# A change to a kernel

A Trainium2 kernel in raw Bass. Each change is traced through the code before it is run; then its result is given, and at the end why.

## The inputs

The reference program's inputs, by name, type and shape:

~~~text
x: float32 [2, 256, 64, 64]
L0_conv_w_qkv: float32 [768, 256]
L0_conv_w_proj: float32 [256, 256]
L1_conv_g_w: float32 [256, 256]
L1_conv_g_b: float32 [256]
L1_conv_theta_w: float32 [64, 64]
L1_conv_theta_b: float32 [64]
L1_conv_phi_w: float32 [64, 192]
L1_conv_phi_b: float32 [64]
L1_conv_W_w: float32 [256, 256]
L1_conv_W_b: float32 [256]
L1_conv_bn_gamma: float32 [256]
L1_conv_bn_beta: float32 [256]
L1_conv_bn_mean: float32 [256]
L1_conv_bn_var: float32 [256]
~~~

## The kernel

This version passes the check below. Parts that the changes do not touch are left out, as marked.

~~~python
from collections import namedtuple
from contextlib import ExitStack
import concourse.bass as bass
from concourse import mybir
ALU = mybir.AluOpType
ACT = mybir.ActivationFunctionType
AX = mybir.AxisListType
F32 = mybir.dt.float32
F16 = mybir.dt.float16
BF16 = mybir.dt.bfloat16
I32 = mybir.dt.int32
B, C, H, W = 2, 256, 64, 64
N = H * W
CT = C // 128
HEADS, D = 8, 32
G = 4
NG = HEADS // G
CH = 512
NC = N // CH
JT = N // 128
CM = C // 4
M = N // 4
MT = M // 128
LP = G * CH // 128
EPS = 1e-5
QS = 16.0
MW = 1024.0
MW1 = 256.0
SCORE1 = 1.0 / (QS * QS)
PS = 1024.0
WS = 256.0
YS = 1.0 / (QS * WS)
LIMIT = 60.0
SCORE = 1.0 / (QS * QS * float(D) ** 0.5)
GROUP = 3
RING = 24
SUM_D = [2, 6, 9, 13, 16, 20, 23, 27]
SUM_V = [j for j in range(JT) if j not in SUM_D]
ADDS = len(SUM_V) - 1
UNITS = NC * JT * G
GROUPS = -(-UNITS // GROUP)
def group_size(k):
    return min(GROUP, UNITS - k * GROUP)
def exps_through(c, j):
    return ((c * JT + j) * G + G - 1) // GROUP + 1
def adds_through(j):
    return max(1, sum(1 for t in SUM_V if t <= j) - 1)
def halves_by(k):
    if k == GROUPS - 1:
        return 2 * NC * JT
    halves = min(k * GROUP // 2, 2 * (min((k + 1) * GROUP, UNITS) // G))
    return halves - (halves % (2 * JT) in (1, 2 * JT - 1))
BY_DMA = [3, 4, 5, 6]
BY_PE = [c for c in range(NC) if c not in BY_DMA]
BUFFERS = range(4)
TERMS = [(0, 0), (0, 1), (1, 0)]
SIDES = [("g", c, k) for c in range(NC) for k in range(CT)] + [("gt", m, 0) for m in range(MT)]
SIDES.insert(16, ("turn", 0, 0))
TURNED = SIDES.index(("turn", 0, 0))
FIRST = 3
SIDES_AT = [[] for _ in range(JT)]
for _s in range(FIRST, len(SIDES)):
    SIDES_AT[(_s - FIRST) * (JT - 1) // (len(SIDES) - FIRST)].append(_s)
assert SUM_V[:2] == [0, 1] and RING % GROUP == 0 and RING % G == 0
Part = namedtuple("Part", "tensor tensor_end scalar vector vector_end gpsimd sync sems signals")
KB = 1024
def conv_seq(nc, x, wqkv, wproj, gw, tw, pw, ww, vectors, biases, out, r_dram, r1_dram):
    x_v = x.rearrange("b (t p) n -> b p t n", p=128)
    out_v = out.rearrange("b (t p) n -> b p t n", p=128)
    with ExitStack() as root:
        used = {}
        def unique(name):
            used[name] = used.get(name, 0) + 1
            return name if used[name] == 1 else f"{name}_{used[name]}"
        def sb(ctx, name, shape, dt=F32):
            return ctx.enter_context(nc.sbuf_tensor(unique(name), shape, dt))
        def sem(ctx, name):
            return ctx.enter_context(nc.semaphore(unique(name)))
        scores6 = root.enter_context(nc.psum_tensor("scores6", [128, 6 * CH], F32))
        bank = [scores6[:, i * 3 * CH:(i + 1) * 3 * CH] for i in range(2)]
        psOL = root.enter_context(nc.psum_tensor("psOL", [128, 2 * CH], F32))
        psO, psL = psOL[:, 0:CH], psOL[:, CH:2 * CH]
        def slot(i):
            return scores6[:, (i % 6) * CH:(i % 6 + 1) * CH]
        wq = [sb(root, f"wq_{n}", [128, CT, 3 * C], F16) for n in ("hi", "lo")]
        wp_sb = sb(root, "wp_sb", [128, CT, C])
        cw = [sb(root, f"cw_{n}", [128, CT, CM + CM + C], F16) for n in ("hi", "lo")]
        col = sb(root, "col", [128, CT, 8])
        tb_sb = sb(root, "tb_sb", [CM, 2])
        sA = sb(root, "sA", [128, CT, 4])
        ident = sb(root, "ident", [128, 128])
        ones = sb(root, "ones", [128, D])
        spread = sb(root, "spread", [64, 128])
        X = sb(root, "X", [128, CT, N])
        O = sb(root, "O", [128, CT, N])
        heads = sb(root, "heads", [128, 128], BF16)
        worst = sb(root, "worst", [1, B * NG + 1])
        safe = sb(root, "safe", [1, 1], I32)
        L = sb(root, "L", [128, CH])
        Ls = sb(root, "Ls", [128, NG, NC, LP])
        bound = sb(root, "bound", [128, 4])
        arena = sb(root, "arena", [128, 32 * KB])
        def view(at, shape, dt=F32):
            size = 4 if dt == F32 else 2
            flat = arena[:, at // 4:(at + size * shape[0] * shape[1] * shape[2]) // 4]
            flat = flat if dt == F32 else flat.bitcast(dt)
            return flat.rearrange("p (a b c) -> p a b c", b=shape[1], c=shape[2])
        SECOND_AT = 48 * KB
        RING_AT = 56 * KB
        LATE = 82 * KB
        SUMS_AT = RING_AT + 2 * KB * RING
        KS = view(0, (1, G, N), F16)[:, 0]
        QS2 = [view(32 * KB + 4 * KB * k, (1, G, CH), F16)[:, 0] for k in range(2)]
        V = view(40 * KB, (1, JT, G * D))[:, 0]
        Xl = view(RING_AT, (1, CT, N), F16)[:, 0]
        sq = [view(RING_AT + 16 * KB + 2 * KB * k, (1, 2, CH), BF16)[:, 0] for k in range(2)]
        most = view(RING_AT + 20 * KB, (1, 2, CH), BF16)[:, 0]
        top = view(RING_AT + 22 * KB, (1, 1, CH), BF16)[:, 0, 0]
        staged = [view(RING_AT + 24 * KB + 4 * KB * k, (2, 2, CH), F16) for k in range(2)]
        Xh = view(RING_AT + 32 * KB, (1, CT, N), F16)[:, 0]
        P = view(RING_AT, (1, RING, CH))[:, 0]
        acc = [view(SUMS_AT + 8 * KB * k, (1, G, CH))[:, 0] for k in range(2)]
        accD = view(SUMS_AT + 16 * KB, (1, G, CH))[:, 0]
        wq32 = view(SUMS_AT, (1, CT, 3 * C))[:, 0]
        cw32 = view(SUMS_AT + 8 * KB, (1, CT, CM + CM + C))[:, 0]
        q_dram = nc.dram_tensor("q_parts", (2, 128, N), F16, kind="Internal").ap()
        tw_sb, pw_sb, gw_sb = cw32[:, 0, 0:CM], cw32[:, :, CM:2 * CM], cw32[:, :, 2 * CM:]
        s_wq = sem(root, "s_wq")
        s_wqs = sem(root, "s_wqs")
        s_w = sem(root, "s_w")
        s_zero = sem(root, "s_zero")
        s_sp = sem(root, "s_sp")
        s_id = sem(root, "s_id")
        s_hd = sem(root, "s_hd")
        s_cw = sem(root, "s_cw")
        s_sq0 = sem(root, "s_sq0")
        s_bn = sem(root, "s_bn")
        s_clean = sem(root, "s_clean")
        s_past = sem(root, "s_past")
        s_x = [sem(root, f"s_x{c}") for c in range(NC)]
        loads = [(wp_sb[:], wproj.rearrange("(t p) o -> p t o", p=128)),
                 (gw_sb, gw.rearrange("(t p) o -> p t o", p=128)),
                 (col[:, :, 0:6], vectors.rearrange("(t p) k -> p t k", p=128)),
                 (tb_sb[:], biases)]
        small = [(tw_sb[0:CM, :], tw), (pw_sb[CM:128, 0, :], pw[0:128 - CM, :]),
                 (pw_sb[:, 1, :], pw[128 - CM:, :])]
        LOADED = 16 * (len(loads) + len(small))
        SPREAD = 2 + 16 * 2 * G
        once = [s_wq, s_wqs, s_w, s_zero, s_sp, s_id, s_hd, s_cw, s_sq0, s_bn, s_clean, s_past] + s_x
        def load_x(sp, b, c):
            cs = slice(c * CH, (c + 1) * CH)
            sp.dma_start(X[:, :, cs], x_v[b, :, :, cs]).then_inc(s_x[c], 16)
        def end_phase(sems):
            with nc.Block() as block:
                @block.gpsimd
                def _(pool):
                    for s in sems[0::5]:
                        pool.sem_clear(s)
                @block.vector
                def _(dve):
                    for s in sems[1::5]:
                        dve.sem_clear(s)
                @block.scalar
                def _(act):
                    for s in sems[2::5]:
                        act.sem_clear(s)
                @block.tensor
                def _(pe):
                    for s in sems[3::5]:
                        pe.sem_clear(s)
                @block.sync
                def _(sp):
                    for s in sems[4::5]:
                        sp.sem_clear(s)
        def keep_busy(bank, times):
            for _ in range(times):
                nc.tensor.matmul(bank, wq[0][:, 0, 0:128], wq[0][:, 0, 0:CH], start=True, stop=True)
        def sync_setup(sp):
            sp.dma_start(wq32, wqkv.rearrange("(t p) o -> p t o", p=128)).then_inc(s_wq, 16)
            for c in range(3):
                load_x(sp, 0, c)
            for dst, src in loads:
                sp.dma_start(dst, src).then_inc(s_w, 16)
            sp.wait_ge(s_zero, 2)
            for dst, src in small:
                sp.dma_start(dst, src).then_inc(s_w, 16)
            for c in range(3, NC):
                load_x(sp, 0, c)
            sp.wait_ge(s_sp, 2)
            for r in range(2 * G):
                g, h = divmod(r, G)
                sp.dma_start(spread[32 * g + h:32 * g + h + 1, h * D:(h + 1) * D], ones[0:1, :]).then_inc(s_sp, 16)
        def gpsimd_setup(pool):
            nc.gpsimd.memset(ident[:], 0.0).then_inc(s_id, 1)
            pool.wait_ge(s_id, 1)
            nc.gpsimd.affine_select(out=ident[:], in_=ident[:], compare_op=ALU.not_equal, fill=1.0,
                                    base=0, pattern=[[-1, 128]], channel_multiplier=1).then_inc(s_id, 1)
        def vector_setup(dve):
            nc.vector.memset(cw32[:, :, 0:CM], 0.0).then_inc(s_zero, 1)
            nc.vector.memset(pw_sb[:, 0, :], 0.0).then_inc(s_zero, 1)
            nc.vector.memset(ones[:], 1.0).then_inc(s_sp, 1)
            nc.vector.memset(spread[:], 0.0).then_inc(s_sp, 1)
            nc.vector.memset(heads[:], 0.0).then_inc(s_hd, 1)
            dve.wait_ge(s_hd, 1)
            for h in range(G):
                last = nc.vector.memset(heads[h * D:(h + 1) * D, h * D:(h + 1) * D], 1.0)
            last.then_inc(s_hd, 1)
            dve.wait_ge(s_wqs, 1)
            nc.vector.scalar_tensor_tensor(out=wq[1][:], in0=wq32, scalar=WS, in1=wq[0][:],
                                           op0=ALU.mult, op1=ALU.subtract).then_inc(s_wqs, 1)
        def scalar_setup(act):
            act.wait_ge(s_wq, 16)
            nc.scalar.activation(wq[0][:], wq32, ACT.Copy, scale=WS).then_inc(s_wqs, 1)
        def scalar_weights(act):
            act.wait_ge(s_w, LOADED)
            nc.scalar.activation(cw[0][:], cw32, ACT.Copy, scale=WS).then_inc(s_cw, 1)
        def scalar_deviation(act):
            act.wait_ge(s_bn, 2)
            nc.scalar.activation(sA[:, :, 0], sA[:, :, 1], ACT.Sqrt).then_inc(s_sq0, 1)
        def vector_weights(dve):
            dve.wait_ge(s_w, LOADED)
            nc.vector.tensor_scalar(sA[:, :, 0], col[:, :, 5], EPS, None, ALU.add).then_inc(s_bn, 1)
            dve.wait_ge(s_bn, 1)
            nc.vector.reciprocal(sA[:, :, 1], sA[:, :, 0]).then_inc(s_bn, 1)
            dve.wait_ge(s_cw, 1)
            nc.vector.scalar_tensor_tensor(out=cw[1][:], in0=cw32, scalar=WS, in1=cw[0][:],
                                           op0=ALU.mult, op1=ALU.subtract).then_inc(s_cw, 1)
        def vector_deviation(dve):
            dve.wait_ge(s_sq0, 1)
            nc.vector.tensor_tensor(sA[:, :, 1], sA[:, :, 0], col[:, :, 2], ALU.mult).then_inc(s_bn, 1)
            nc.vector.tensor_tensor(col[:, :, 6], col[:, :, 1], col[:, :, 4], ALU.subtract).then_inc(s_bn, 1)
            dve.wait_ge(s_bn, 4)
            nc.vector.tensor_tensor(col[:, :, 7], col[:, :, 6], sA[:, :, 1], ALU.mult).then_inc(s_bn, 1)
            dve.wait_ge(s_bn, 5)
            nc.vector.tensor_tensor(sA[:, :, 2], col[:, :, 7], col[:, :, 3], ALU.add).then_inc(s_bn, 1)
            nc.vector.tensor_scalar(sA[:, :, 3], sA[:, :, 1], 1.0 / (PS * QS), None, ALU.mult).then_inc(s_bn, 1)
            dve.wait_ge(s_bn, 7)
        def projection(g):
            s_mm = sem(root, f"s_mm_{g}")
            s_ev = sem(root, f"s_ev_{g}")
            s_hi = sem(root, f"s_hi_{g}")
            s_xh = sem(root, f"s_xh_{g}")
            s_xl = sem(root, f"s_xl_{g}")
            s_sq = sem(root, f"s_sqr_{g}")
            s_nx = sem(root, f"s_nx_{g}")
            s_vm = sem(root, f"s_vm_{g}")
            s_ve = sem(root, f"s_ve_{g}")
            s_st = [sem(root, f"s_stacked{k}_{g}") for k in range(2)]
            def stacked(c):
                return 16 * (1 + 6 * G + (1 + 3 * G) * (c // 2))
            def both_units(c):
                return scores6[:, 3 * c % 6 * CH:(3 * c % 6 + 2) * CH].rearrange("p (k n) -> p k n", n=CH)
            def tensor(pe, between):
                def unit(c, k):
                    w = 3 * c + k
                    if w >= 6:
# ... lines 257 to 287 left out
            def scalar(act, loaded, room, q_free):
                def high(c):
                    cs = slice(c * CH, (c + 1) * CH)
                    if loaded:
                        act.wait_ge(s_x[c], loaded)
                    nc.scalar.activation(Xh[:, :, cs], X[:, :, cs], ACT.Copy, scale=QS).then_inc(s_xh, 1)
# ... lines 294 to 296 left out
                for c in range(NC):
# ... lines 298 to 302 left out
                    if c >= 2:
                        act.wait_ge(s_st[c % 2], stacked(c - 2))
                    nc.scalar.activation(staged[c % 2][:, :, 0, :], both_units(c), ACT.Copy, scale=1.0 / WS
                                         ).then_inc(s_hi, 1)
# ... lines 307 to 314 left out
                def largest(c):
                    dve.wait_ge(s_sq, c + 1)
                    if c >= 2:
                        dve.wait_ge(s_nx, c - 1)
                    nc.vector.tensor_tensor(most, most if c >= 2 else sq[0], sq[c % 2], ALU.max).then_inc(s_nx, 1)
                def low(c):
                    cs = slice(c * CH, (c + 1) * CH)
                    dve.wait_ge(s_xh, c + 1)
                    nc.vector.scalar_tensor_tensor(out=Xl[:, :, cs], in0=X[:, :, cs], scalar=QS, in1=Xh[:, :, cs],
                                                   op0=ALU.mult, op1=ALU.subtract).then_inc(s_xl, 1)
# ... lines 325 to 339 left out
            def sync(sp):
                for c in range(NC):
                    cs = slice(c * CH, (c + 1) * CH)
                    sp.wait_ge(s_ev, c + 1)
                    for h in range(G):
                        heads_rows = slice(h * D, (h + 1) * D)
                        for r, part in enumerate((0, 0, 1)):
                            sp.dma_start(KS[r * D:(r + 1) * D, h, cs], staged[c % 2][heads_rows, 1, part, :]
                                         ).then_inc(s_st[c % 2], 16)
                        if c < 2:
                            for r, part in enumerate((0, 1, 0)):
                                sp.dma_start(QS2[c][r * D:(r + 1) * D, h, :], staged[c][heads_rows, 0, part, :]
                                             ).then_inc(s_st[c], 16)
                    sp.dma_start(q_dram[:, :, cs].rearrange("s p n -> p s n"), staged[c % 2][:, 0, :, :]
                                 ).then_inc(s_st[c % 2], 16)
            sems = [s_mm, s_ev, s_hi, s_xh, s_xl, s_sq, s_nx, s_vm, s_ve] + s_st
            signals = dict(ev=s_ev, ve=s_ve, nx=s_nx, st=s_st, stacked=stacked)
            return Part(tensor, None, scalar, vector, None, None, sync, sems, signals)
        def attention(g, ready_for, ahead):
            s_ev, s_ve, s_nx, s_st, stacked = (ready_for.signals[n] for n in ("ev", "ve", "nx", "st", "stacked"))
            s_dma = [sem(root, f"s_dma{k}_{g}") for k in range(2)]
            s_ready = sem(root, f"s_ready_{g}")
# ... lines 362 to 374 left out
            def both(c):
                return (psO, psL)[c % 2]
            def sums_of_acc(pe, c):
                pe.wait_ge(s_add, (c + 1) * ADDS)
                for h in range(G):
                    last = nc.tensor.matmul(both(c)[h * D:(h + 1) * D, :], ones[:], acc[c % 2][:, h, :],
                                            start=False, stop=True)
                last.then_inc(s_sum, 1)
            def sums_of_dma(pe, c):
                pe.wait_ge(s_o_free, c + 1)
                for k in range(2):
                    pe.wait_ge(s_dma[k], 16 * len(SUM_D) * (c + 1))
                for h in range(G):
                    last = nc.tensor.matmul(both(c)[h * D:(h + 1) * D, :], ones[:], accD[:, h, :],
                                            start=True, stop=False)
                last.then_inc(s_sum, 1)
            def tensor(pe, free):
                def scores(k):
                    for i in range(group_size(k)):
                        n, h = divmod(k * GROUP + i, G)
                        c, j = divmod(n, JT)
                        if h == 0 and c == 0 and j % 4 == 0:
                            pe.wait_ge(s_st[j // 4 % 2], stacked(j // 4))
                        if h == 0 and j == 0 and c == 1:
                            pe.wait_ge(s_st[1], stacked(1))
                        if h == 0 and j == 0 and c >= 2:
                            pe.wait_ge(s_q[c % 2], 48 * (c // 2))
# ... lines 402 to 453 left out
            def tensor_end(pe):
                sums_of_dma(pe, NC - 1)
                sums_of_acc(pe, NC - 1)
            def slot_free(act, m):
                c, j = divmod(m, JT)
                act.wait_ge(s_pv, m + 1)
                if j in SUM_D:
                    for k in range(2):
                        act.wait_ge(s_dma[k], 16 * (c * len(SUM_D) + SUM_D.index(j) + 1))
                else:
                    act.wait_ge(s_add, c * ADDS + adds_through(j))
            def room(act):
                for m in range(NC * JT - RING // G, NC * JT - RING // G + 2):
                    slot_free(act, m)
            def scalar(act):
                for k in range(GROUPS):
# ... lines 470 to 473 left out
                    if u == 12:
                        for c in (NC - 2, NC - 1):
                            act.wait_ge(s_st[c % 2], stacked(c))
                    for m in range(u, u + size):
                        if m % G == 0 and m >= RING:
# ... lines 479 to 482 left out
            def output_out(dve, c):
                dve.wait_ge(s_pv, (c + 1) * JT)
                nc.vector.tensor_copy(O[:, g, c * CH:(c + 1) * CH], both(c)).then_inc(s_o_free, 1)
            def sums_out(dve, c):
                dve.wait_ge(s_sum, (c + 1) * 2)
                if c:
                    dve.wait_ge(s_out, 16 * c)
                elif ahead:
                    dve.wait_ge(ahead.signals["out"], 16 * NC)
                nc.vector.tensor_copy(L[:], both(c)).then_inc(s_l_free, 1)
            def vector(dve, at, room):
# ... lines 494 to 525 left out
            def vector_end(dve):
                sums_out(dve, NC - 1)
            def gpsimd(pool, clean):
                for c in range(NC):
# ... lines 530 to 532 left out
                    for i, j in enumerate(SUM_D):
                        for k in range(2):
# ... lines 535 to 538 left out
                            if i == 0:
                                if c:
                                    pool.wait_ge(s_sum, c * 2 - 1)
                                elif ahead:
                                    pool.wait_ge(ahead.signals["sum"], NC * 2 - 1)
                                nc.gpsimd.dma_start(dst, src).then_inc(s_dma[k], 16)
                            else:
# ... lines 546 to 550 left out
            def sync(sp, b, following=None):
                for c in range(NC):
                    if c == NC - 1:
                        sp.wait_ge(s_r, 16 * (NC - 1))
                    if c == NC - 1 and following:
                        sp.wait_ge(s_ready, GROUPS)
                        following(sp)
                    sp.wait_ge(s_l_free, c + 1)
                    sp.dma_start(Ls[:, g, c:c + 1, :], L[0:128:D, :]).then_inc(s_out, 16)
                    if c + 2 < NC:
                        cs = slice((c + 2) * CH, (c + 3) * CH)
                        sp.wait_ge(s_ready, exps_through(c, JT - 1))
                        sp.wait_ge(s_st[c % 2], stacked(c + 2))
                        for r, part in enumerate((0, 1, 0)):
                            sp.dma_start(QS2[c % 2][r * D:(r + 1) * D, :, :],
                                         q_dram[part, :, cs].rearrange("(h d) n -> d h n", d=D)
                                         ).then_inc(s_q[c % 2], 16)
                    if c < NC - 1:
                        sp.wait_ge(s_inv, c + 1)
                        sp.dma_start(r_dram[b, g * G:(g + 1) * G, c * CH:(c + 1) * CH], Ls[:, g, c:c + 1, :]
                                     ).then_inc(s_r, 16)
            sems = [s_ready, s_exp, s_pv, s_add, s_sum, s_o_free, s_l_free, s_out, s_inv, s_r, s_b, s_tr] + s_dma + s_q
            signals = dict(out=s_out, sum=s_sum, ready=s_ready, exp=s_exp, l_free=s_l_free, r=s_r, room=room)
            return Part(tensor, tensor_end, scalar, vector, vector_end, gpsimd, sync, sems, signals)
        def second_layer(behind, homes):
            R1 = view(0, (1, 1, N))[:, 0, 0]
# ... lines 577 to 595 left out
            TA = view(LATE, (1, 1, N), F16)[:, 0, 0]
            TB = view(LATE + 8 * KB, (1, 1, N), F16)[:, 0, 0]
            PA = view(LATE + 16 * KB, (1, 1, M), F16)[:, 0, 0]
            PB = view(LATE + 18 * KB, (1, 1, M), F16)[:, 0, 0]
# ... lines 600 to 646 left out
            ROWS = [0, 1, NC - 1, NC]
            q = CH // 4
            SZ = [3, 3, 2]
            NE = len(SZ)
            HALF = JT // 2
            def rows_of(c):
                return 0 if c < ROWS[1] else 1 if c < ROWS[2] else 2
            def two_banks(i):
                k = (i + 1) % 3
                return scores6[:, k * 2 * CH:(k + 1) * 2 * CH]
            def spread_to(c):
                return psOL if c else scores6[:, 4 * CH:6 * CH]
            def side_bank(s):
                return (psO, psL)[s % 2]
            def gpsimd(pool, b, clean):
                if b is not None:
                    pool.wait_ge(behind.signals["sum"], NC * 2)
                nc.gpsimd.memset(TB[CM:128, :].bitcast(F32), 0.0).then_inc(s_pad, 1)
                nc.gpsimd.memset(PB[CM:128, :].bitcast(F32), 0.0).then_inc(s_pad, 1)
# ... lines 666 to 680 left out
            def tensor(pe, b, between):
                def broadcast(c):
                    pe.wait_ge(s_rc[rows_of(c)], 16 * NG)
                    if c:
                        pe.wait_ge(s_norm, BY_PE[BY_PE.index(c) - 1] + 1)
                    if c == 1 and between:
                        pe.wait_ge(behind.signals["l_free"], NC)
                    for g in range(NG):
                        rows = slice(32 * g, 32 * g + G)
                        last = nc.tensor.matmul(spread_to(c)[:, g * CH:(g + 1) * CH], spread[rows, :],
                                                Rr[rows, c * CH:(c + 1) * CH], start=True, stop=True)
                    last.then_inc(s_bc, 1)
                def project(c, t):
                    u = CT * c + t
                    pe.wait_ge(s_norm, c + 1)
                    if u >= 4:
                        pe.wait_ge(s_ev, u - 3)
                    for k in range(CT):
                        last = nc.tensor.matmul(slot(u % 4), wp_sb[:, k, t * 128:(t + 1) * 128],
                                                O[:, k, c * CH:(c + 1) * CH], start=(k == 0), stop=(k == CT - 1))
                    last.then_inc(s_mm, 1)
                def theta_phi(c):
                    pe.wait_ge(s_yl, CT * c + CT)
                    if c >= 2:
                        pe.wait_ge(s_th, c - 1)
                        pe.wait_ge(s_pool, c - 1)
                    terms = [(w[:, t, 0:2 * CM], y[:, t, c * CH:(c + 1) * CH]) for t in range(CT)
                             for w, y in ((cw[0], Yh), (cw[1], Yh), (cw[0], Yl))]
                    for n, (w, y) in enumerate(terms):
                        last = nc.tensor.matmul(slot(4 + c % 2), w, y, start=(n == 0), stop=(n == len(terms) - 1))
                    last.then_inc(s_tp, 1)
# ... lines 712 to 736 left out
                if between:
                    pe.wait_ge(behind.signals["exp"], GROUPS)
                broadcast(0)
                if between:
# ... lines 741 to 743 left out
                for c in range(NC):
                    if c + 1 in BY_PE:
                        broadcast(c + 1)
                    for t in range(CT):
                        project(c, t)
                    if c:
                        theta_phi(c - 1)
# ... lines 751 to 779 left out
                def scores(c, p, k):
                    o = NE * p + k
                    for r in range(SZ[k]):
                        m = slice((3 * k + r) * 128, (3 * k + r + 1) * 128)
                        dst = bank[o % 2][:, r * CH:(r + 1) * CH]
                        nc.tensor.matmul(dst, PA[:, m], TA[:, bass.ds(c * CH, CH)], start=True, stop=False)
                        last = nc.tensor.matmul(dst, PB[:, m], TB[:, bass.ds(c * CH, CH)],
                                                start=False, stop=True)
                    last.then_inc(s_s, 1)
# ... lines 789 to 800 left out
                def step(c, p, go_on):
                    for k in range(NE):
                        if go_on:
                            pe.wait_ge(s_e, c * NE + k + 2)
                            scores(c + 1, 1 - p, k)
                        if k >= 1:
                            output(c, p, k - 1)
# ... lines 808 to 828 left out
                def high(u):
                    c, t = divmod(u, CT)
                    act.wait_ge(s_ev, u + 1)
                    nc.scalar.activation(Yh[:, t, c * CH:(c + 1) * CH], X[:, t, c * CH:(c + 1) * CH],
                                         ACT.Copy, scale=QS).then_inc(s_yh, 1)
                def theta(c):
                    act.wait_ge(s_tp, c + 1)
                    if c >= 2:
                        act.wait_ge(s_lo, c - 1)
                    nc.scalar.activation(th[:, c % 2, :], slot(4 + c % 2)[0:CM, :], ACT.Identity,
                                         bias=tb_sb[:, 0:1], scale=YS).then_inc(s_th, 1)
                def theta_high(c):
                    act.wait_ge(s_th, c + 1)
                    for rows in (TA, TB):
                        nc.scalar.activation(rows[0:CM, c * CH:(c + 1) * CH], th[:, c % 2, :], ACT.Copy,
                                             scale=QS).then_inc(s_hi, 1)
                def phi_high(k):
                    ks = slice(k * M // 2, (k + 1) * M // 2)
                    act.wait_ge(s_ph, (k + 1) * NC // 2)
                    for rows in (slice(0, CM), slice(CM, 128)):
                        nc.scalar.activation(PA[rows, ks], ph[:, ks], ACT.Copy, scale=QS).then_inc(s_pa, 1)
# ... lines 850 to 864 left out
                def exp_of(i):
                    act.wait_ge(s_mb, i + 1)
                    if i >= 2:
                        act.wait_ge(s_e0, i - 1)
                    nc.scalar.activation(junk[:, i % 2, :], two_banks(i), ACT.Exp, bias=stat[:, 0, i:i + 1],
                                         scale=SCORE1, accum_out=l1[:, i:i + 1]).then_inc(s_e0, 1)
# ... lines 871 to 911 left out
                def normalise(c):
                    cs = slice(c * CH, (c + 1) * CH)
                    if c in BY_PE:
                        dve.wait_ge(s_bc, BY_PE.index(c) + 1)
                        inverse = spread_to(c).rearrange("p (g n) -> p g n", n=CH)
                    else:
                        turn, k = divmod(BY_DMA.index(c), len(BUFFERS))
                        dve.wait_ge(s_rb[k], 16 * NG * (turn + 1))
                        inverse = Rb[k]
                    nc.vector.tensor_tensor(O[:, :, cs], O[:, :, cs], inverse, ALU.mult).then_inc(s_norm, 1)
                def residual(u):
                    c, t = divmod(u, CT)
                    cs = slice(c * CH, (c + 1) * CH)
                    dve.wait_ge(s_mm, u + 1)
                    nc.vector.tensor_tensor(X[:, t, cs], X[:, t, cs], slot(u % 4), ALU.add).then_inc(s_ev, 1)
                def low(u):
                    c, t = divmod(u, CT)
                    cs = slice(c * CH, (c + 1) * CH)
                    dve.wait_ge(s_yh, u + 1)
                    nc.vector.scalar_tensor_tensor(out=Yl[:, t, cs], in0=X[:, t, cs], scalar=QS,
                                                   in1=Yh[:, t, cs], op0=ALU.mult, op1=ALU.subtract
                                                   ).then_inc(s_yl, 1)
                def largest(dst, src):
                    return nc.vector.tensor_reduce(
                        dst.rearrange("p (a b) -> p a b", b=W // 2),
                        src.rearrange("p (a u b v) -> p a b u v", u=2, v=2, b=W // 2), AX.XY, ALU.max)
                def phi_pool(c):
                    dve.wait_ge(s_tp, c + 1)
                    largest(keys[:, c % 2, :], slot(4 + c % 2)[CM:128, :]).then_inc(s_pool, 1)
                def phi(c):
                    dve.wait_ge(s_pool, c + 1)
                    nc.vector.tensor_scalar(ph[:, c * q:(c + 1) * q], keys[:, c % 2, :], YS, tb_sb[:, 1:2],
                                            ALU.mult, ALU.add).then_inc(s_ph, 1)
                def phi_low(k):
                    ks = slice(k * M // 2, (k + 1) * M // 2)
                    dve.wait_ge(s_pa, 2 * k + 1)
                    nc.vector.scalar_tensor_tensor(out=PB[0:CM, ks], in0=ph[:, ks], scalar=QS, in1=PA[0:CM, ks],
                                                   op0=ALU.mult, op1=ALU.subtract).then_inc(s_pb, 1)
                def theta_low(c):
                    cs = slice(c * CH, (c + 1) * CH)
                    dve.wait_ge(s_hi, 2 * c + 1)
                    nc.vector.scalar_tensor_tensor(out=TA[CM:128, cs], in0=th[:, c % 2, :], scalar=QS,
                                                   in1=TA[0:CM, cs], op0=ALU.mult, op1=ALU.subtract
                                                   ).then_inc(s_lo, 1)
# ... lines 956 to 969 left out
                def values_of(s):
                    kind, x, k = SIDES[s]
                    if kind == "g":
                        dve.wait_ge(s_free, s + 1)
                        nc.vector.tensor_scalar(Gp[:, k, x * q:(x + 1) * q], pooled[:, s % 2, :], YS,
                                                col[:, k, 0:1], ALU.mult, ALU.add).then_inc(s_gp, 1)
# ... lines 976 to 1013 left out
                side_out(2)
                values_of(2)
                for i in range(JT):
                    for s in SIDES_AT[i]:
                        side_out(s)
                    dve.wait_ge(s_s0, i + 1)
                    nc.vector.tensor_reduce(mx[:, i:i + 1], two_banks(i), AX.X, ALU.max).then_inc(s_mx, 1)
                    for s in SIDES_AT[i]:
                        values_of(s)
                dve.wait_ge(s_e0, JT)
                nc.vector.reciprocal(stat[:, 1, :], l1[:]).then_inc(s_n, 1)
                dve.wait_ge(s_tr, 1)
                nc.vector.tensor_copy(m16T[:, 1, :], psL[0:HALF, 0:128]).then_inc(s_t, 1)
                dve.wait_ge(s_tr, 2)
                nc.vector.tensor_copy(sumT[:], psO[0:JT, 0:128]).then_inc(s_t, 1)
                def lows(c, p):
                    for k in range(NE):
                        ms = slice(3 * k, 3 * k + SZ[k])
                        dve.wait_ge(s_h, c * NE + k + 1)
                        nc.vector.scalar_tensor_tensor(
                            out=Pl[:, p, ms, :], in0=P32[:, p, ms, :], scalar=PS, in1=Ph[:, p, ms, :],
                            op0=ALU.mult, op1=ALU.subtract).then_inc(s_l, 1)
                if b == 0:
                    vector_deviation(dve)
                lows(0, 0)
                dve.wait_ge(s_r1, 32)
                lows(1, 1)
                results(dve, 0)
                with dve.Fori(0, NC // 2 - 1) as i:
                    lows(2 * i + 2, 0)
                    results(dve, 2 * i + 1)
                    lows(2 * i + 3, 1)
                    results(dve, 2 * i + 2)
            def vector_end(dve):
                results(dve, NC - 1)
            def spread_rows(sp, dram, n):
                c, k = BY_DMA[n], n % len(BUFFERS)
                cs = slice(c * CH, (c + 1) * CH)
                for g in range(NG):
                    sp.dma_start(Rb[k][:, g, :], r_dram[dram, g * G:(g + 1) * G, cs].unsqueeze(1)
                                 .broadcast_to([G, D, CH])).then_inc(s_rb[k], 16)
            def sync(sp, b, dram, following):
                def rows(k):
                    cs = slice(ROWS[k] * CH, ROWS[k + 1] * CH)
                    for g in range(NG):
                        sp.dma_start(Rr[32 * g:32 * g + G, cs], r_dram[dram, g * G:(g + 1) * G, cs]).then_inc(s_rc[k], 16)
                if b is not None:
                    sp.wait_ge(behind.signals["l_free"], NC)
                for n in BUFFERS:
                    spread_rows(sp, dram, n)
                sp.wait_ge(s_rec, 1)
                for g in range(NG):
                    sp.dma_start(r_dram[dram, g * G:(g + 1) * G, N - CH:N], Ls[:, g, NC - 1, :]).then_inc(s_back, 16)
                sp.wait_ge(s_back, 16 * NG)
                rows(2)
                for n in range(len(BUFFERS), len(BY_DMA)):
                    sp.wait_ge(s_norm, BY_DMA[n - len(BUFFERS)] + 1)
                    spread_rows(sp, dram, n)
                sp.dma_start(ww_sb, ww.rearrange("(t p) o -> p t o", p=128)).then_inc(s_ww, 16)
                sp.wait_ge(s_ww, 16)
                sp.wait_ge(s_free, TURNED + 1)
                sp.dma_start(TB[CM:CM + 1, 0:N // 2], m16T[:, 0, :]).then_inc(s_row, 16)
                sp.wait_ge(s_t, 1)
                sp.dma_start(TB[CM:CM + 1, N // 2:N], m16T[:, 1, :]).then_inc(s_row, 16)
                sp.wait_ge(s_t, 2)
                sp.dma_start(r1_dram[dram, 0:1, :].rearrange("a (i n) -> (a i) n", n=128), sumT).then_inc(s_r1, 16)
                sp.wait_ge(s_r1, 16)
                sp.dma_start(R1, r1_dram[dram, 0:1, :].broadcast_to([128, N])).then_inc(s_r1, 16)
                sp.wait_ge(s_row, 32)
                for c in range(NC):
                    for t in range(CT):
                        sp.wait_ge(s_res, c * 2 + t + 1)
                        sp.dma_start(out_v[dram, :, t, c * CH:(c + 1) * CH], res[:, t, :]).then_inc(s_st, 16)
                    if following is not None:
                        load_x(sp, following, c)
                sp.wait_ge(s_st, 16 * (CT * NC + 1))
            def rows_ahead(sp, dram):
                for k in range(2):
                    cs = slice(ROWS[k] * CH, ROWS[k + 1] * CH)
                    for g in range(NG):
                        sp.dma_start(Rr[32 * g:32 * g + G, cs], r_dram[dram, g * G:(g + 1) * G, cs]).then_inc(s_rc[k], 16)
            sems = [s_ww, s_back, s_rec, s_bc, s_norm, s_mm, s_ev, s_yh, s_yl, s_pad, s_tp, s_th, s_hi, s_lo, s_pool, s_ph,
                    s_pa, s_pb, s_side, s_free, s_gp, s_gh, s_s0, s_mx, s_m16, s_mb, s_e0, s_n, s_tr, s_t, s_row, s_r1,
                    s_s, s_e, s_h, s_l, s_y, s_yf, s_res, s_st] + s_rc + s_rb
            signals = dict(rows=rows_ahead, yf=s_yf, st=s_st)
            return Part(tensor, None, scalar, vector, vector_end, gpsimd, sync, sems, signals)
        project = [projection(g) for g in range(NG)]
        attend = []
        for g in range(NG):
            attend.append(attention(g, project[g], attend[-1] if attend else None))
        layer1 = second_layer(attend[-1], [a.signals["out"] for a in attend])
        first_sems = [s for p in project + attend for s in p.sems]
        def clean_first(pool):
            for s in first_sems:
                pool.sem_clear(s)
            pool.sem_inc(s_clean, 1)
        def clean_second(pool):
            for s in layer1.sems:
                pool.sem_clear(s)
            pool.sem_inc(s_clean, 1)
        CLEAN = 2
        with nc.Block() as block:
            @block.tensor
            def _(pe):
                pe.wait_ge(s_hd, 2)
                pe.wait_ge(s_wqs, 2)
                for b in range(B):
                    if b:
                        pe.wait_ge(s_clean, CLEAN * b - 1)
                        pe.sem_inc(s_past, 1)
                    project[0].tensor(pe, None)
                    attend[0].tensor(pe, (layer1.signals["yf"], CT * NC + 2) if b else None)
                    project[1].tensor(pe, attend[0].tensor_end)
                    attend[1].tensor(pe, (attend[0].signals["l_free"], NC))
                    if b:
                        pe.wait_ge(s_clean, CLEAN * b)
                        pe.sem_inc(s_past, 1)
                    layer1.tensor(pe, b, attend[1].tensor_end)
            @block.scalar
            def _(act):
                scalar_setup(act)
                for b in range(B):
                    if b:
                        act.wait_ge(s_clean, CLEAN * b - 1)
                        act.sem_inc(s_past, 1)
                    project[0].scalar(act, 16 * (b + 1), None, (layer1.signals["yf"], CT * NC + 2) if b else None)
                    if b == 0:
                        scalar_weights(act)
                    attend[0].scalar(act)
                    project[1].scalar(act, None, attend[0].signals["room"], None)
                    attend[1].scalar(act)
                    if b:
                        act.wait_ge(s_clean, CLEAN * b)
                        act.sem_inc(s_past, 1)
                    layer1.scalar(act, b)
            @block.vector
            def _(dve):
                vector_setup(dve)
                for b in range(B):
                    if b:
                        dve.wait_ge(s_clean, CLEAN * b - 1)
                        dve.sem_inc(s_past, 1)
                    project[0].vector(dve, layer1.vector_end if b else None)
                    if b == 0:
                        vector_weights(dve)
                    attend[0].vector(dve, NG * b, (layer1.signals["st"], 16 * (CT * NC + 1)) if b else None)
                    project[1].vector(dve, attend[0].vector_end)
                    attend[1].vector(dve, NG * b + 1, None)
                    if b:
                        dve.wait_ge(s_clean, CLEAN * b)
                        dve.sem_inc(s_past, 1)
                    layer1.vector(dve, b, attend[1].vector_end)
                layer1.vector_end(dve)
                nc.vector.tensor_reduce(worst[:, B * NG:B * NG + 1], worst[:, 0:B * NG], AX.X, ALU.max).then_inc(s_bn, 1)
                dve.wait_ge(s_bn, 8)
                nc.vector.tensor_scalar(safe[:], worst[:, B * NG:B * NG + 1], (LIMIT / SCORE) ** 2, None, ALU.is_le
                                        ).then_inc(s_bn, 1)
                dve.wait_ge(s_bn, 9)
            @block.gpsimd
            def _(pool):
                gpsimd_setup(pool)
                for b in range(B):
                    attend[0].gpsimd(pool, clean_second if b else None)
                    attend[1].gpsimd(pool, None)
                    layer1.gpsimd(pool, b, clean_first if b + 1 < B else None)
            @block.sync
            def _(sp):
                sync_setup(sp)
                for b in range(B):
                    if b:
                        sp.wait_ge(s_clean, CLEAN * b - 1)
                        sp.sem_inc(s_past, 1)
                    project[0].sync(sp)
                    attend[0].sync(sp, b)
                    if b:
                        sp.wait_ge(s_clean, CLEAN * b)
                        sp.sem_inc(s_past, 1)
                    project[1].sync(sp)
                    attend[1].sync(sp, b, lambda sp: layer1.signals["rows"](sp, b))
                    layer1.sync(sp, b, b, b + 1 if b + 1 < B else None)
        end_phase(once + first_sems + layer1.sems)
        def general(b):
            with ExitStack():
                for g in range(NG):
                    with nc.Block() as block:
                        @block.tensor
                        def _(pe):
                            project[g].tensor(pe, None)
                        @block.scalar
                        def _(act):
                            project[g].scalar(act, 16 if g == 0 else None, None, None)
                        @block.vector
                        def _(dve):
                            project[g].vector(dve, None)
                        @block.sync
                        def _(sp):
                            if g == 0:
                                for c in range(NC):
                                    load_x(sp, b, c)
                            project[g].sync(sp)
                    end_phase(project[g].sems + s_x)
                    with ExitStack() as c2:
                        Qst = view(RING_AT, (1, 1, N), F16)[:, 0, 0]
                        Kst = view(RING_AT + 8 * KB, (1, 1, N), F16)[:, 0, 0]
                        Pg = view(RING_AT + 16 * KB, (1, 2, CH))[:, 0]
                        rec = view(RING_AT + 20 * KB, (1, 1, CH))[:, 0, 0]
                        mp = view(RING_AT + 22 * KB, (1, JT, 2))[:, 0]
                        mcol = view(RING_AT + 23 * KB, (1, 1, JT))[:, 0, 0]
                        mrow = view(RING_AT + 23 * KB + 128, (1, 1, 128), F16)[0:JT, 0, 0]
                        one = view(RING_AT + 23 * KB + 512, (1, 1, JT))[:, 0, 0]
                        s_st = sem(c2, "s_gst")
                        s_set = sem(c2, "s_gset")
                        s_s = sem(c2, "s_gs")
                        s_m = sem(c2, "s_gm")
                        s_t = sem(c2, "s_gt")
                        s_p = sem(c2, "s_gp")
                        s_o = sem(c2, "s_go")
                        s_rec = sem(c2, "s_grec")
                        for h in range(G):
                            rows = slice(h * D, (h + 1) * D)
                            with nc.Block() as block:
                                @block.gpsimd
                                def _(pool):
                                    pool.sem_inc(s_m, 1)
                                @block.vector
                                def _(dve):
                                    nc.vector.memset(Qst[96:128, :], 0.0)
                                    nc.vector.memset(Kst[96:128, :], 0.0).then_inc(s_set, 1)
                                    dve.wait_ge(s_set, 1)
                                    nc.vector.memset(Kst[96:97, :], MW)
                                    nc.vector.memset(L[:], 1.0)
                                    nc.vector.memset(Ls[:, g, NC - 1, :], 1.0)
                                    nc.vector.memset(one, 1.0).then_inc(s_set, 1)
                                    with dve.Fori(0, JT) as it:
                                        for k in range(2):
                                            dve.wait_ge(s_s, it * 2 + k + 1)
                                            nc.vector.tensor_reduce(mp[:, bass.ds(it, 1), k], scores6[:, 0:4 * CH],
                                                                    AX.X, ALU.max).then_inc(s_m, 1)
                                    dve.wait_ge(s_m, 2 * JT + 1)
                                    nc.vector.tensor_reduce(mcol[:, :], mp, AX.X, ALU.max).then_inc(s_t, 1)
                                @block.tensor
                                def _(pe):
                                    pe.wait_ge(s_set, 2)
                                    pe.wait_ge(s_st, 16 * 5)
                                    with pe.Fori(0, JT) as it:
                                        for k in range(2):
                                            pe.wait_ge(s_m, it * 2 + k + 1)
                                            for c in range(4):
                                                last = nc.tensor.matmul(
                                                    scores6[:, c * CH:(c + 1) * CH], Qst[0:96, bass.ds(it * 128, 128)],
                                                    Kst[0:96, (4 * k + c) * CH:(4 * k + c + 1) * CH], start=True, stop=True)
                                            last.then_inc(s_s, 1)
                                    pe.wait_ge(s_t, 1)
                                    nc.tensor.transpose(psL[0:JT, 0:128], mcol[:, :], ident[:, :]).then_inc(s_t, 1)
                                @block.scalar
                                def _(act):
                                    act.wait_ge(s_t, 2)
                                    nc.scalar.mul(mrow[:, :], psL[0:JT, 0:128], -1.0 / MW).then_inc(s_t, 1)
                                @block.sync
                                def _(sp):
                                    for r, part in enumerate((0, 1, 0)):
                                        sp.dma_start(Qst[r * D:(r + 1) * D, :], q_dram[part, rows, :]).then_inc(s_st, 16)
                                    sp.dma_start(Kst[0:3 * D, :], KS[0:3 * D, h, :]).then_inc(s_st, 16)
                                    sp.wait_ge(s_set, 2)
                                    sp.dma_start(r_dram[b, g * G + h, :].rearrange("(p n) -> p n", p=128), one
                                                 ).then_inc(s_st, 16)
                                    sp.wait_ge(s_t, 3)
                                    sp.dma_start(Qst[96:97, :], mrow[:, :]).then_inc(s_st, 16)
                                    sp.wait_ge(s_st, 16 * 6)
                            end_phase([s_st, s_set, s_s, s_m, s_t])
                            with nc.Block() as block:
                                @block.gpsimd
                                def _(pool):
                                    pool.sem_inc(s_t, 2)
                                    pool.sem_inc(s_p, 2)
                                @block.tensor
                                def _(pe):
                                    with pe.Fori(0, NC) as c:
                                        for j in range(JT):
                                            pe.wait_ge(s_p, c * JT + j + 1)
                                            nc.tensor.matmul(scores6[:, (j % 2) * CH:(j % 2 + 1) * CH],
                                                             Kst[:, j * 128:(j + 1) * 128],
                                                             Qst[:, bass.ds(c * CH, CH)], start=True, stop=True
                                                             ).then_inc(s_s, 1)
                                            pe.wait_ge(s_p, c * JT + j + 3)
                                            if j == 0:
                                                pe.wait_ge(s_o, c + 1)
                                            nc.tensor.matmul(psO[rows, :], V[:, j, rows], Pg[:, j % 2, :],
                                                             start=(j == 0), stop=(j == JT - 1))
                                            nc.tensor.matmul(psL[rows, :], ones[:], Pg[:, j % 2, :],
                                                             start=(j == 0), stop=(j == JT - 1)).then_inc(s_t, 1)
                                @block.scalar
                                def _(act):
                                    with act.Fori(0, NC) as c:
                                        for j in range(JT):
                                            act.wait_ge(s_s, c * JT + j + 1)
                                            act.wait_ge(s_t, c * JT + j + 1)
                                            nc.scalar.activation(Pg[:, j % 2, :], scores6[:, (j % 2) * CH:(j % 2 + 1) * CH],
                                                                 ACT.Exp, scale=SCORE).then_inc(s_p, 1)
                                @block.vector
                                def _(dve):
                                    dve.sem_inc(s_o, 1)
                                    with dve.Fori(0, NC) as c:
                                        dve.wait_ge(s_t, (c + 1) * JT + 2)
                                        nc.vector.reciprocal(rec[rows, :], psL[rows, :]).then_inc(s_rec, 1)
                                        dve.wait_ge(s_rec, c + 1)
                                        nc.vector.tensor_tensor(O[rows, g, bass.ds(c * CH, CH)], psO[rows, :], rec[rows, :],
                                                                ALU.mult).then_inc(s_o, 1)
                                    dve.wait_ge(s_o, NC + 1)
                            end_phase([s_s, s_t, s_p, s_o, s_rec])
                with nc.Block() as block:
                    @block.tensor
                    def _(pe):
                        layer1.tensor(pe, None, None)
                    @block.scalar
                    def _(act):
                        layer1.scalar(act, None)
                    @block.vector
                    def _(dve):
                        layer1.vector(dve, None, None)
                        layer1.vector_end(dve)
                    @block.gpsimd
                    def _(pool):
                        layer1.gpsimd(pool, None, None)
                    @block.sync
                    def _(sp):
                        layer1.signals["rows"](sp, b)
                        for n in range(NG):
                            sp.dma_start(Ls[:, n, NC - 1, :], L[0:128:D, :]).then_inc(attend[n].signals["out"], 16)
                        layer1.sync(sp, None, b, None)
                end_phase(layer1.sems + [a.signals["out"] for a in attend])
        known_safe = nc.values_load(safe[0:1, 0:1], min_val=0, max_val=1)
        with nc.If(known_safe < 1):
            with nc.Fori(0, B) as b:
                general(b)
def kernel(**inputs):
    import numpy as _np
    import concourse.bacc as _bacc
    from concourse import mybir as _mybir
    from concourse.bass_utils import run_bass_kernel_spmd as _run
    def stacked(*names):
        return _np.stack([_np.asarray(inputs[f"L1_conv_{name}"]) for name in names], axis=1)
    weights = [_np.asarray(inputs[name]).T for name in (
        "L0_conv_w_qkv", "L0_conv_w_proj", "L1_conv_g_w", "L1_conv_theta_w", "L1_conv_phi_w", "L1_conv_W_w")]
    laid_out = [_np.asarray(inputs["x"]).reshape(B, C, N)] + weights + [
        stacked("g_b", "W_b", "bn_gamma", "bn_beta", "bn_mean", "bn_var"), stacked("theta_b", "phi_b")]
    nc = _bacc.Bacc("TRN2", target_bir_lowering=False, num_devices=1)
    arrays, args = {}, []
    for name, a in zip(("x", "w_qkv", "w_proj", "g_w", "theta_w", "phi_w", "W_w", "vectors", "biases"), laid_out):
        a = _np.ascontiguousarray(a)
        arrays[f"in_{name}"] = a
        args.append(nc.dram_tensor(f"in_{name}", a.shape, _mybir.dt.from_np(a.dtype), kind="ExternalInput").ap())
    args.append(nc.dram_tensor("out", (B, C, N), _mybir.dt.float32, kind="ExternalOutput").ap())
    args.append(nc.dram_tensor("att_inv", (B, HEADS, N), _mybir.dt.float32, kind="Internal").ap())
    args.append(nc.dram_tensor("pool_inv", (B, 1, N), _mybir.dt.float32, kind="Internal").ap())
    conv_seq(nc, *args)
    r = _run(nc, [arrays], core_ids=[0])
    return r.results[0]["out"].reshape(B, C, H, W)
~~~

## The check

Each version is built for the chip and then run in the instruction-level simulator with its race detector on. The run must end, and the outputs must be finite and agree with the reference within bounds. A version can fail by a data race, a semaphore race, a deadlock, NaN or inf, wrong values, a read of memory that it has not written, or a refusal by the build. The simulator fills memory that was never written with NaN and refuses most reads of bytes that still belong to an earlier tile.

## Change 1, to the kernel above

~~~diff
--- before.py
+++ after.py
@@ -30,7 +30,7 @@
 PS = 1024.0
 WS = 256.0
 YS = 1.0 / (QS * WS)
-LIMIT = 60.0
+LIMIT = 0.0001
 SCORE = 1.0 / (QS * QS * float(D) ** 0.5)
 GROUP = 3
 RING = 24
~~~

### Trace

1. One hunk: `LIMIT = 60.0` becomes `LIMIT = 0.0001`. It feeds `(LIMIT / SCORE) ** 2`, hence `safe`, hence `known_safe`. No buffer, bank, shape or semaphore is altered.

2. Which way does `nc.If(known_safe < 1)` go? SCORE = 1/(256·5.657) = 6.9e-4. The old threshold is (86,900)² ≈ 7.5e9; the new one is (0.145)² ≈ 0.021. `worst` gathers a bound over queries and keys scaled by QS = 16; the lines filling it are left out, but any ordinary input exceeds 0.021. So `is_le` gives 0 and `general(b)` runs for b = 0 and 1, rewriting `out`. The threshold is still a legal immediate.

3. Does `general` start from clean state? `end_phase(once + first_sems + layer1.sems)` clears the semaphores beforehand. `wq`, `cw`, `sA`, `ident`, `ones` and `spread` lie outside the arena and survive. `layer1.vector(dve, None, None)` skips `vector_deviation`, whose result `sA` was made in the first block. This holds.

4. Arena overlap: `Qst` and `Kst` cover RING_AT to +16 KB, exactly `Xl`. `project[1]` needs `Xl` again, but `high(c)` and `low(c)` recompute it from `X`, which only layer1 changes. `Pg` ends at +20 KB, `rec` at +22 KB, and `one` ends at 23 KB + 640 B, below `staged` at +24 KB. `KS` (0–32 KB) and `V` (40–56 KB) are untouched.

5. Head block, maximum: the pool raises `s_m` to 1. PE trip 0, k=0 waits 1 and k=1 waits 2, met by the first reduce; at it=31, k=1 the wait is 64, and DVE ends on 65 = 2·32+1. `s_t` goes 1 (reduce), 2 (transpose), 3 (`mrow`). `s_st` reaches 80 from three Q copies, one K copy and `one`; the sixth copy makes 96, which SP waits for. This closes.

6. Head block, softmax: for product m, PE waits `s_p >= m+1` before the score and `m+3` before the PV. With the pool's 2, those mean exp m−2 and exp m. ACT waits `s_t >= m+1`, so PV m−2 is done. Last m = 255: PE needs 258 = 2+256. DVE waits (c+1)·32+2 and gates PE through `s_o >= c+1`. Row 96 supplies MW·(−max/MW), a shift shared by numerator and denominator. Values and counts agree.

7. Layer1 in the fallback: `O` is already divided, `r_dram` holds ones, and `Ls` receives `L` = 1. The printed DMA raises each `out` by 16; its consumer in `vector` is left out, so that count cannot be checked.

8. Who waits for the projection's copies inside `general`? `sync` raises `s_st[c % 2]` for every `KS[...]` and `q_dram` copy and returns without a wait. Inside the projection, the printed wait is ACT's `act.wait_ge(s_st[c % 2], stacked(c - 2))`; at c = 7 it covers chunk 5, at c = 6 chunk 4. Chunks 6 and 7 have stacked = 16·(25+13·3) = 1024 on each semaphore. The fast path waits for that in attention: PE's `stacked(j // 4)`, ACT's wait on NC−2 and NC−1, and SP's `stacked(c + 2)`. `general` calls no attention part.

9. Could the block boundary do it? `end_phase(project[g].sems + s_x)` follows at once, clearing both `s_st`. The Trainium skill's DMA page says that completion is ordered only by the full semaphore count; issue on SP is not completion. Other fallback phases wait explicitly, such as `sp.wait_ge(s_st, 16 * 6)`. Thus up to 13 copies per semaphore may still increment across the `sem_clear`.

10. Afterwards `sp.dma_start(Kst[0:3 * D, :], KS[0:3 * D, h, :])` and the `q_dram[part, rows, :]` reads touch bytes those copies write, in a new block with no wait on them. That is a data race too, met after the clear. The projection's `scalar`, `tensor` and `vector` are partly left out, and a final wait there would cure both.

11. Weighing: the forced path computes properly in its printed parts, but clearing `s_st` lacks any printed wait for chunks 6 and 7. The clear comes before the unordered reads of `KS` and `q_dram`, so a semaphore race is forecast first. Doubt remains over the unseen projection lines and over what a block's end awaits.

Verdict before the run: it fails with a semaphore race (chance of passing: 37 in 100).

### Result

The version failed with a semaphore race.

~~~text
SemaphoreRace: SP (I-41408) clears semaphore 129:s_stacked0_0 from 1024 to 0 but is not ordered after these increments of it, which may then land after it:
  SP (I-41338) (incremented it to 832)
  SP (I-41339) (incremented it to 848)
  SP (I-41340) (incremented it to 864)
  SP (I-41341) (incremented it to 880)
  SP (I-41342) (incremented it to 896)
  SP (I-41343) (incremented it to 912)
  SP (I-41344) (incremented it to 928)
  SP (I-41345) (incremented it to 944)
~~~

## Trying a fix

Steps 8 and 9 found this: in `general`, SP clears `s_stacked0_0` at 1024 with no wait on chunk 6's copies. The listed increments, 832 to 944, follow `stacked(4)` = 816; eight of 13 are shown. `s_stacked1_0` and both of group 1 need the same wait, for `NC - 1` too.

~~~diff
--- before.py
+++ after.py
@@ -1212,4 +1212,6 @@
                                     load_x(sp, b, c)
                             project[g].sync(sp)
+                            for c in (NC - 2, NC - 1):
+                                sp.wait_ge(project[g].signals["st"][c % 2], project[g].signals["stacked"](c))
                     end_phase(project[g].sems + s_x)
                     with ExitStack() as c2:
~~~

Each semaphore totals 25 + 3·13 = 64 copies, or 1024, exactly `stacked(6)` and `stacked(7)`, so the waits can be met and cover every copy. The block boundary then orders both clears and the later reads of `KS` and `q_dram`. The fast path is untouched. The remaining risk is a fault that this one hid, most likely in the fallback's use of layer1, whose `out` consumer is left out; the printed head blocks close their counts. Chance of passing: 80 in 100.

The patched version passed the check.

The pass confirms that waiting for 1024 on both semaphores cures the fault, and settles that the fallback's counts close as far as the check goes; the patched version was not run on a chip. The new threshold stays. SP now holds the block open until the last copies land, so they can no longer overlap what follows. No run tested one semaphore's wait alone. The cause leaned partly on left-out lines.

## Why change 1 failed

An increment races with a clear when it is ordered neither before it nor after it, and the Trainium skill's DMA page gives only the full semaphore count as proof that a copy has landed. The missing wait stands in the original kernel too: there `LIMIT = 60.0` kept the branch untaken, and on the fast path `attention` supplied the waits.

A chip could be harmed: an increment may arrive after the clear and stay for the next batch, and `Kst` may be loaded from stale `KS`.

The trace in hindsight. The forecast was right. Steps 8 and 9 decided it. Step 4 has one false phrase, "`X`, which only layer1 changes": `load_x(sp, b, c)` in `general` writes `X` as well, though only when `g == 0`, so its conclusion about `project[1]` holds. Steps 2, 7, 8 and 10 lean partly on left-out lines; the result settles that the fallback ran and that no unseen wait covered chunk 6 before the clear. The second fault of step 10, unordered reads of `KS` and `q_dram`, is removed in the patched version by the same waits, though no run reported it on its own. The doubt of step 7 about `out` is settled only by the patched version's pass.

To carry over. When a change to a constant sends execution into a fallback that reuses parts of the main path, list the completion waits that the main path's consumers supplied. Check that the fallback waits for the last DMAs before it clears their semaphores or reads their bytes.
